# A change to a kernel

A Trainium2 kernel in raw Bass for eight cores. Each change is traced through the code before it is run; then its result is given, and at the end why.

## The inputs

From the reference program:

~~~python
kernel_name = 'mk_xattn_ffn_d2_seqx_r4_7e9017'
~~~

The reference program's inputs, by name, type and shape, before any split over the cores:

~~~text
x: float32 [16, 512, 256]
ctx_1024: float32 [16, 64, 256]
mask_Bx1xSxS2_fk0: float32 [16, 1, 512, 64]
mask_Bx1xSxS2_ik1: int32 [16, 1, 512, 64]
L0_xattn_Wq: float32 [256, 256]
L0_xattn_bq: float32 [256]
L0_xattn_Wk: float32 [256, 256]
L0_xattn_bk: float32 [256]
L0_xattn_Wv: float32 [256, 256]
L0_xattn_bv: float32 [256]
L0_xattn_Wo: float32 [256, 256]
L0_xattn_bo: float32 [256]
L0_ffn_w_gate: float32 [768, 256]
L0_ffn_w_up: float32 [768, 256]
L0_ffn_w_down: float32 [256, 768]
L1_xattn_Wo: float32 [256, 256]
L1_xattn_bo: float32 [256]
L1_ffn_gate_w: float32 [16, 256]
L1_ffn_e_bias: float32 [16]
L1_ffn_gate_proj: float32 [16, 128, 256]
L1_ffn_up_proj: float32 [16, 128, 256]
L1_ffn_down_proj: float32 [16, 256, 128]
L1_ffn_shared_gate_w: float32 [128, 256]
L1_ffn_shared_up_w: float32 [128, 256]
L1_ffn_shared_down_w: float32 [256, 128]
~~~

## The kernel

This version passes the check below. Parts that the changes do not touch are left out, as marked.

~~~python
import math
from contextlib import ExitStack
import concourse.bass as bass
from concourse import mybir
P = 128
F32, F16, BF16 = mybir.dt.float32, mybir.dt.float16, mybir.dt.bfloat16
I32, I16, U16, U32 = mybir.dt.int32, mybir.dt.int16, mybir.dt.uint16, mybir.dt.uint32
ALU, ACT, AX = mybir.AluOpType, mybir.ActivationFunctionType, mybir.AxisListType
RMAX = bass.bass_isa.ReduceOp.max
B, S, D = 16, 512, 256
CORES = 8
OWN = B // CORES
NT_OWN = OWN * S // P
KEYS, HEADS, HD = 64, 16, 16
NT = B * S // P
TPB = S // P
KC = D // P
HPP = P // HD
HPG = HPP // 2
GROUP = P // 2
PAIRS = HEADS // 2
VC = HD + 1
FF = 768
NI = FF // P
QB = 32
NE, INTER = 16, 128
GROUPS, PER_GROUP, TOPK_GROUP, TOP_K, SCALING = 4, 4, 2, 4, 2.5
WS = 64.0
# ... lines 29 to 34 stand in the diff
    shape = list(a.shape)
    shape[axis] = n
    return a.to_broadcast(shape)
LAGS = ((0, 1, 2, 3, 4, 5, 6, 7, 8, 9, 10, 11, 12), (0, 1, 1, 2, 3, 3, 4, 5, 6, 7, 8, 9, 10))
PAIR_AT = tuple(PAIRS // KC * m + HPG // 2 * e + i for e in range(2) for m in range(KC) for i in range(HPG // 2))
class Tiles:
    def __init__(self, count, unroll, depth):
        self.count, self.unroll, self.depth = count, unroll, depth
    def run(self, eng, step):
        for n in range(self.count + self.depth):
            step(n // self.unroll, n % self.unroll, lambda lag, n=n: 0 <= n - lag < self.count)
# ... lines 46 to 58 left out
class Stage:
    cleared = []
# ... lines 61 to 65 left out
    def __exit__(self, *a):
        for sem in self.sems:
            self.nc.gpsimd.sem_clear(sem)
        for sem in Stage.cleared:
            self.nc.release_semaphore(sem)
        Stage.cleared = self.sems
# ... lines 72 to 74 left out
    def sem(self, name):
        self.sems.append(self.nc.alloc_semaphore(f"{self.name}_{name}"))
        return self.sems[-1]
def constants(nc, g):
    with Stage(nc, "const") as st:
        zeroed = st.sem("zeroed")
        written = st.sem("written")
        with nc.Block() as block:
            @block.gpsimd
            def _(pool):
# ... lines 85 to 87 left out
                nc.gpsimd.affine_select(out=g.ident32[:, :], in_=g.ident32[:, :], compare_op=ALU.not_equal,
                                        fill=1.0, base=0, pattern=[[-1, P]], channel_multiplier=1).then_inc(written, 1)
                nc.gpsimd.affine_select(out=g.row_head[:, :, :], in_=g.row_head[:, :, :], compare_op=ALU.is_ge,
                                        fill=0.0, base=0, pattern=[[-HD, HPP], [0, KEYS]],
                                        channel_multiplier=1).then_inc(written, 1)
                pool.wait_ge(written, 2)
                nc.gpsimd.affine_select(out=g.row_head[:, :, :], in_=g.row_head[:, :, :], compare_op=ALU.is_ge,
                                        fill=0.0, base=HD - 1, pattern=[[HD, HPP], [0, KEYS]],
                                        channel_multiplier=-1).then_inc(written, 1)
            @block.vector
            def _(dve):
# ... lines 99 to 102 left out
                nc.vector.tensor_tensor(g.head_mask[:, :, :], g.row_head[:, 0:HPG], g.row_head[:, HPG:HPP], ALU.add)
                nc.vector.tensor_tensor(g.head_col[:, :], g.row_head[:, 0:HPG, 0], g.row_head[:, HPG:HPP, 0], ALU.add)
def finish_stats(nc, eng, g, side, sems, nt):
    steps, var_ready, std_ready, done = sems
    if side == "act":
        eng.wait_ge(var_ready, 1)
        nc.scalar.activation(g.rstd[:, 0:nt], g.var[:, 0:nt], ACT.Sqrt).then_inc(std_ready, 1)
        return
    chain = Chain(eng, steps)
    even_m, even_v = g.stats[:, 0:nt, 1], g.stats[:, 0:nt, 2]
    odd_m, odd_v = g.stats[:, 0:nt, 4], g.stats[:, 0:nt, 5]
    chain(nc.vector.tensor_tensor(g.mean[:, 0:nt], even_m, odd_m, ALU.add))
    chain(nc.vector.tensor_scalar(g.mean[:, 0:nt], g.mean[:, 0:nt], 0.5, None, ALU.mult))
    chain(nc.vector.tensor_tensor(g.var[:, 0:nt], even_m, odd_m, ALU.subtract))
    chain(nc.vector.tensor_tensor(g.var[:, 0:nt], g.var[:, 0:nt], g.var[:, 0:nt], ALU.mult))
    chain(nc.vector.tensor_scalar(g.var[:, 0:nt], g.var[:, 0:nt], 0.25, EPS, ALU.mult, ALU.add))
    chain(nc.vector.tensor_tensor(g.rstd[:, 0:nt], even_v, odd_v, ALU.add))
    chain(nc.vector.tensor_scalar(g.rstd[:, 0:nt], g.rstd[:, 0:nt], 1.0 / D, None, ALU.mult))
    nc.vector.tensor_tensor(g.var[:, 0:nt], g.var[:, 0:nt], g.rstd[:, 0:nt], ALU.add).then_inc(var_ready, 1)
    eng.wait_ge(std_ready, 1)
    chain(nc.vector.reciprocal(g.rstd[:, 0:nt], g.rstd[:, 0:nt]))
    nc.vector.scalar_tensor_tensor(g.shift[:, 0:nt], g.mean[:, 0:nt], -1.0, g.rstd[:, 0:nt], ALU.mult, ALU.mult).then_inc(done, 1)
def attention_prep(nc, g, io, layer, kbd, vbd, wq, wo):
    NB = B if layer == 0 else OWN
    EARLY = 4
    with Stage(nc, f"prep{layer}") as st:
# ... lines 129 to 145 left out
        sems = (st.sem("stat_steps"), st.sem("var_ready"), st.sem("std_ready"), st.sem("rstd_ready"))
# ... lines 147 to 159 left out
        with nc.Block() as block:
# ... lines 161 to 203 left out
            def _(act):
# ... lines 205 to 209 left out
                if layer == 0:
                    for h in range(KC):
                        for c in range(2):
# ... lines 213 to 215 left out
                            nc.scalar.activation(k_parts[:, 0, h, 512 * c:512 * (c + 1)], ps[:, n], ACT.Identity,
                                                 bias=key_bias[:, h:h + 1], scale=1.0 / WS).then_inc(k_hi, 1)
                if layer == 1:
                    act.wait_ge(split_hi, 1)
                for h in range(KC):
                    if layer == 0:
                        act.wait_ge(k_hi, 2 * h + 2)
                    for head in range(HPG):
                        nc.scalar.activation(kbd[:, 0, :, h, head, :], k_parts[:, 0, h, :].rearrange("p (b k) -> p b k", b=NB), ACT.Copy,
                                             scale=g.head_col[:, head:head + 1])
                if layer == 0:
                    act.wait_ge(ones_set, 2)
                    for b in range(B):
                        act.wait_ge(v_product, b + 1)
                        for e in range(2):
                            rows = slice(KEYS * e, KEYS * (e + 1))
                            nc.scalar.activation(vbd[rows, b, :, VC * e:VC * e + HD],
                                                 ps[rows, 4 + b % 4, 0:PAIRS * HD].rearrange("p (a d) -> p a d", d=HD),
                                                 ACT.Copy, scale=1.0 / WS).then_inc(v_stored, 1)
# ... lines 235 to 264 left out
            def _(dve):
# ... lines 266 to 272 left out
                def stats_of(b):
                    dve.wait_ge(x_loaded[b], 16)
                    for t in range(TPB):
                        last = nc.vector.bn_stats(g.stats[:, TPB * b + t, :], g.res[:, TPB * b + t, :])
# ... lines 277 to 285 left out
                if layer == 0:
# ... lines 287 to 290 left out
                    for n in range(2 * KC):
# ... lines 292 to 294 left out
                        nc.vector.tensor_scalar(raw, ps[:, n], 1.0 / WS, key_bias[:, h:h + 1], ALU.mult, ALU.add).then_inc(k_lo, 1)
# ... lines 296 to 310 left out
def attention(nc, g, io, layer, res, kbd, vbd, wq, wo):
    LN, HT, QP, SC, MX, EX, PT, AV, NORM, OT, OUT, RES, BN = LAGS[layer]
    NB = B if layer == 0 else OWN
    pipe = Tiles(NB * TPB, TPB, BN)
    with Stage(nc, f"attn{layer}") as st:
# ... lines 316 to 324 left out
        if layer == 0:
            q_parts = st.sb("q_parts", [P, 2, 2, KC, P], F16)
            fill = st.sb("fill", [P, HEADS, KEYS], F32)
            mask = st.sb("mask", [P, TPB, KEYS], F32)
        else:
            mask = st.sb("mask", [P, TPB, KEYS], I32)
            mask_fill = st.sb("mask_fill", [P, TPB, KEYS], BF16)
        mask_loaded = [st.sem(f"mask_loaded{t}") for t in range(TPB)]
        s = {k: st.sem(k) for k in (
            "normed", "h_t", "h_hi", "h_lo", "q", "q_hi", "q_lo", "scores", "mask_used", "fill", "filled", "max",
            "shifted", "exp", "p_t", "p_t_out", "av", "recip", "heads", "o_t", "o_hi", "o_lo", "projected",
            "y", "residual", "stats", "stored")}
# ... lines 337 to 345 left out
        with nc.Block() as block:
            @block.sync
            def _(sp):
# ... lines 349 to 351 left out
                LATE = -(-BN // TPB) + 1
                def load_masks(c):
                    for t in range(TPB):
                        sp.wait_ge(s["mask_used" if layer == 0 else "fill"], (c - 1) * TPB + t + 1)
# ... lines 356 to 368 left out
            def _(pool):
                def step(r, j, live):
                    n = TPB * r + j
                    if live(RES):
                        u = n - RES
                        pool.wait_ge(s["y"], u + 1)
                        nc.gpsimd.tensor_tensor(res[:, u, :], res[:, u, :], y[:, (j - RES) % 2], ALU.add).then_inc(s["residual"], 1)
                    if layer == 0 and live(SC):
                        u, slot = n - SC, (j - SC) % 4
                        pool.wait_ge(s["fill"], u + 1)
                        nc.gpsimd.tensor_tensor(probs[:, slot], probs[:, slot], fill[:, :, :], ALU.add).then_inc(s["filled"], 1)
# ... lines 380 to 386 left out
            def _(pe):
                def step(r, j, live):
# ... lines 389 to 407 left out
                    if live(OT):
                        u, slot = n - OT, (j - OT) % 2
                        pe.wait_ge(s["heads"], u + 1)
                        wait(pe, s["o_lo"], u)
# ... lines 412 to 416 left out
                    if live(SC):
                        u = n - SC
                        batch = r + (j - SC) // TPB
                        pe.wait_ge(s["q_lo" if layer == 0 else "h_lo"], u + 1)
                        wait(pe, s["mask_used" if layer == 0 else "shifted"], u)
                        q = q_parts[:, (j - SC) % 2] if layer == 0 else h_parts[:, (j - SC) % 4]
                        if layer == 1:
                            pe.wait_ge(s["fill"], u + 1)
                            for e in range(2):
                                nc.tensor.matmul(ps[:, 1 + e, :], g.identb[:, :], bc(mask_fill[:, (j - SC) % 4], 1, HPP), start=True, stop=False)
# ... lines 427 to 453 left out
                    if live(OUT):
                        u, slot = n - OUT, (j - OUT) % 2
                        pe.wait_ge(s["o_lo"], min(u + 1 + OUT - OT, NB * TPB) if layer == 0 else u + 1)
# ... lines 457 to 465 left out
            def _(act):
                def step(r, j, live):
# ... lines 468 to 485 left out
                    if live(OT):
# ... lines 487 to 489 left out
                        nc.scalar.copy(o_parts[:, slot, 0], ps_o[:, :, :]).then_inc(s["o_hi"], 1)
                    if live(LN):
                        u, slot = n, j % 2
                        wait(act, s["h_t"], u - 1)
                        nc.scalar.activation(normed[:, slot], res[:, u, :], ACT.Identity, bias=g.shift[:, u:u + 1],
                                             scale=g.rstd[:, u:u + 1]).then_inc(s["normed"], 1)
                    if live(EX):
                        u, slot = n - EX, (j - EX) % 4
                        act.wait_ge(s["shifted"], u + 1)
                        nc.scalar.activation(probs[:, slot], probs[:, slot], ACT.Exp, scale=exp_scale).then_inc(s["exp"], 1)
# ... lines 500 to 508 left out
            def _(dve):
                def step(r, j, live):
# ... lines 511 to 515 left out
                    if layer == 1 and live(LN):
# ... lines 517 to 519 left out
                        nc.vector.tensor_scalar(mask_fill[:, slot], mask[:, slot], 0.0, -1e20, ALU.is_equal,
                                                ALU.mult).then_inc(s["fill"], 1)
# ... lines 522 to 531 left out
                    if live(OT):
                        u, slot = n - OT, (j - OT) % 2
                        dve.wait_ge(s["o_hi"], u + 1)
                        nc.vector.tensor_tensor(o_parts[:, slot, 1], ps_o[:, :, :], o_parts[:, slot, 0], ALU.subtract).then_inc(s["o_lo"], 1)
                    if layer == 0 and live(QP):
                        u, slot = n - QP, (j - QP) % 2
                        dve.wait_ge(s["q_hi"], u + 1)
                        for m in range(KC):
                            last = nc.vector.scalar_tensor_tensor(q_parts[:, slot, 1, m], ps_q[:, m], g.query_bias[:, m:m + 1],
                                                                  q_parts[:, slot, 0, m], ALU.add, ALU.subtract)
                        last.then_inc(s["q_lo"], 1)
                    if live(SC):
                        u, slot = n - SC, (j - SC) % 4
# ... lines 545 to 547 left out
                        if layer == 0:
                            batch = r + (j - SC) // TPB
# ... lines 550 to 553 left out
                    if live(SC):
                        u, slot = n - SC, (j - SC) % 4
                        t = probs[:, slot]
                        if layer == 0:
                            dve.wait_ge(s["mask_used"], u + 1)
                            wait(dve, s["filled"], u)
                            nc.vector.tensor_scalar(fill[:, :, :], t, 0.0, -1e9 / exp_scale, ALU.is_equal, ALU.mult).then_inc(s["fill"], 1)
# ... lines 561 to 564 left out
                    if live(BN):
                        u = n - BN
                        dve.wait_ge(s["residual"], u + 1)
                        nc.vector.bn_stats(g.stats[:, u, :], res[:, u, :])
# ... lines 569 to 574 left out
PAIR_I = NI // 2
# ... lines 576 to 595 left out
def dequantise(nc, chain, raw, ratio, w_int, block_max, block_step, block_inv, done):
# ... lines 597 to 602 left out
    nc.vector.tensor_tensor(ratio.rearrange("p (b q) -> p b q", q=QB), w_int[:, :].rearrange("p (b q) -> p b q", q=QB),
                            bc(block_step[:, :], 2, QB), ALU.mult).then_inc(done, 1)
    chain.wait_for(done)
# ... lines 606 to 608 left out
        at = FF * which + P * (2 * pair + e)
# ... lines 610 to 633 left out
def ffn_in(nc, g, io, w_gu, w_d, scratch, x, own_gate, own_up):
# ... lines 635 to 637 left out
    at = 4 * WCOLS
# ... lines 639 to 655 left out
    with Stage(nc, "ffn_in") as st:
# ... lines 657 to 669 left out
        rows = st.sb("rows", [P, METRICS], I32)
# ... lines 671 to 690 left out
        fall_back = st.sb("fall_back", [P, 1], I32)
        full_peaks = st.sb("full_peaks", [P, 2, NC * PAIR_I], F32)
        sems = (st.sem("stat_steps"), st.sem("var_ready"), st.sem("std_ready"), st.sem("rstd_ready"))
        raw_loaded = [st.sem(f"raw_loaded{n}") for n in range(3)]
        cand_loaded = g.cand_loaded
        s = {k: st.sem(k) for k in (
            "lane", "steps", "dequantised", "w_hi", "w_lo", "squared", "w_t", "w_stored", "applied", "spilled", "h_t", "h16",
# ... lines 698 to 702 left out
        f = {k: st.sem(f"full_{k}") for k in (
            "rounded", "h_t", "h_hi", "h_lo", "unit", "raw_peak", "gate_int", "sig", "sig_int", "value", "up", "peak", "row_unit",
            "all_unit", "scaled", "row_value", "all_value", "row_product", "all_product", "steps")}
# ... lines 706 to 714 left out
        with nc.Block() as block:
# ... lines 716 to 728 left out
            def _(pool):
                nc.gpsimd.iota(lane[:, :], pattern=[[0, 1]], base=0, channel_multiplier=1,
                               allow_small_or_imprecise_dtypes=True).then_inc(s["lane"], 1)
                def apply(n):
                    for u in range(STEP * n, STEP * (n + 1)):
                        last = nc.gpsimd.tensor_scalar(g.res[:, u, :], g.res[:, u, :], g.rstd[:, u:u + 1],
                                                       g.shift[:, u:u + 1], ALU.mult, ALU.add)
# ... lines 736 to 775 left out
            def _(pe):
# ... lines 777 to 824 left out
                def turn_rows(rows_of, done):
# ... lines 826 to 828 left out
                    last.then_inc(done, 1)
# ... lines 830 to 872 left out
            def _(act):
# ... lines 874 to 886 left out
                for n in range(STEPS):
                    for j in range(STEP):
# ... lines 889 to 893 left out
                        nc.scalar.activation(x[:, n % 2, j, GATE:UP + 1, :].rearrange("p m n -> p (m n)"), banks, ACT.Abs,
                                             scale=1.0 / WS)
                        nc.scalar.activation(x[:, n % 2, j, GATED], banks[:, 0:FF], ACT.Silu, scale=1.0 / WS).then_inc(s["silu"], 1)
# ... lines 897 to 910 left out
                def integers(out, of, done):
                    nc.scalar.activation(out, of, ACT.Identity, bias=col(g, ROUND), scale=col(g, INV_H)).then_inc(done, 1)
                def high_part(out, done):
                    nc.scalar.activation(out, h_banks, ACT.Identity, bias=col(g, UNROUND)).then_inc(done, 1)
# ... lines 915 to 942 left out
                def own_gates(unit):
                    slot = 2 * (2 * unit % SLOTS)
                    act.wait_ge(s["own_unit"], 2 * unit + 1)
                    nc.scalar.activation(own_gate[:, unit], g.psum[:, slot:slot + 2, :], ACT.Identity, scale=col(g, K_G)).then_inc(s["own_gate"], 1)
                def own_sigs(unit):
# ... lines 948 to 950 left out
                    nc.scalar.activation(own_sig[:, :, :], own_gate[:, unit], ACT.Sigmoid, scale=col(g, S_G)).then_inc(s["own_sig"], 1)
                    act.wait_ge(s["own_sig"], unit + 1)
                    nc.scalar.activation(own_sig_int[:, unit], own_sig[:, :, :], ACT.Copy, scale=65536.0).then_inc(s["own_sig_int"], 1)
                for n, cols in enumerate((slice(P, 2 * P), slice(2 * P, 3 * P))):
                    nc.scalar.activation(gate_int[:, n], cand_gate[:, :, cols], ACT.Identity, scale=col(g, K_G)).then_inc(s["cand_gate"], 1)
# ... lines 956 to 960 left out
                    nc.scalar.activation(cand_gate[:, :, 0:P], gate_int[:, n], ACT.Sigmoid, scale=col(g, S_G)).then_inc(s["cand_sig"], 1)
                    act.wait_ge(s["cand_sig"], n + 1)
                    nc.scalar.activation(sig_int[:, n], cand_gate[:, :, 0:P], ACT.Copy, scale=65536.0).then_inc(s["cand_sig_int"], 1)
# ... lines 964 to 969 left out
                with act.If(wanted > 0):
                    visit = 0
                    gates = 0
                    for n in range(len(FULL)):
# ... lines 974 to 992 left out
                        nc.scalar.activation(place, g.psum[:, slot:slot + 2, :], ACT.Identity, scale=col(g, K_G)).then_inc(f["gate_int"], 1)
                        act.wait_ge(f["gate_int"], gates)
                        nc.scalar.activation(own_sig[:, :, :], place, ACT.Sigmoid, scale=col(g, S_G)).then_inc(f["sig"], 1)
                        act.wait_ge(f["sig"], gates)
                        nc.scalar.activation(own_sig_int[:, 0], own_sig[:, :, :], ACT.Copy, scale=65536.0).then_inc(f["sig_int"], 1)
            @block.vector
            def _(dve):
                finish_stats(nc, dve, g, "dve", sems, NT)
                chain = Chain(dve, s["steps"])
# ... lines 1002 to 1006 left out
                for t in range(2):
                    dve.wait_ge(s["squared"], t + 1)
                    nc.vector.tensor_reduce(row_norm[:, t, :], raw[:, t].rearrange("p (i d) -> p i d", d=D), AX.X, ALU.add)
# ... lines 1010 to 1061 left out
                nc.vector.tensor_scalar(rows[:, :], index[:, :, 0], float(P), lane[:, :], ALU.mult, ALU.add).then_inc(s["rows"], 1)
# ... lines 1063 to 1068 left out
                def low_part(out, hi, done):
                    nc.vector.scalar_tensor_tensor(out, h_banks, MAGIC, hi, ALU.subtract, ALU.subtract).then_inc(done, 1)
# ... lines 1071 to 1104 left out
                chain(nc.vector.tensor_scalar(near[:, :], norm[:, :], 0.0216 / WS, 2e-7, ALU.mult, ALU.add))
                chain(nc.vector.tensor_scalar(exact[:, GATE:UP + 1], g.scal[:, M_G:M_U + 1], col(g, S_H), None, ALU.mult))
                chain(nc.vector.scalar_tensor_tensor(slack[:, GATE:UP + 1], exact[:, GATE:UP + 1], 6.2e-4, near[:, :], ALU.mult, ALU.add))
# ... lines 1108 to 1111 left out
                chain(nc.vector.scalar_tensor_tensor(near[:, 0:1], near[:, 0:1], 1.1, near[:, 1:2], ALU.mult, ALU.add))
# ... lines 1113 to 1120 left out
                chain(nc.vector.scalar_tensor_tensor(slack[:, GATED:GATED + 1], exact[:, GATED:GATED + 1], 1e-3, near[:, 0:1], ALU.mult, ALU.add))
                chain(nc.vector.scalar_tensor_tensor(near[:, 0:1], exact[:, GATED:GATED + 1], 2e-5, slack[:, GATED:GATED + 1], ALU.mult, ALU.add))
                chain(nc.vector.tensor_scalar(near[:, 1:2], exact[:, GATED:GATED + 1], near[:, 0:1], slack[:, UP:UP + 1], ALU.add, ALU.mult))
                chain(nc.vector.scalar_tensor_tensor(near[:, 0:1], near[:, 0:1], exact[:, UP:UP + 1], near[:, 1:2], ALU.mult, ALU.add))
# ... lines 1125 to 1130 left out
                chain(nc.vector.scalar_tensor_tensor(slack[:, PROD:PROD + 1], exact[:, PROD:PROD + 1], 6e-4, near[:, 0:1], ALU.mult, ALU.add))
                chain(nc.vector.tensor_tensor(floor[:, :], floor[:, :], slack[:, :], ALU.add))
# ... lines 1133 to 1140 left out
                with dve.If(wanted > 0):
                    again = Chain(dve, f["steps"])
# ... lines 1143 to 1191 left out
                    dve.wait_ge(f["all_product"], 1)
                    output_scales(again, nc, g)
class Region:
    def __init__(self, words):
        self.words, self.at = words, 0
    def take(self, dt, *shape):
        size = math.prod(shape) * (2 if dt in (F32, I32) else 1)
        part = self.words[:, self.at:self.at + size]
        self.at += size
        assert self.at <= self.words.shape[1]
# ... lines 1202 to 1224 stand in the diff
    T, CHUNKS, PAIR_T = NT_OWN, OWN, TPB // 2
    WN = 2 * KC * INTER + D
    EXPERTS, WBUF, RAWBUF, PBUF, DOWN_LAG = NE + 1, 3, 3, 3, 2
    UNITS = EXPERTS * OWN
    ORDER = [(x, c) for c in range(OWN) for x in range(2)] + [(x, c) for x in range(2, EXPERTS) for c in range(OWN)]
    LATEST = [max(n for n in range(UNITS) if ORDER[n][0] == x) for x in range(EXPERTS)]
    BEFORE = [max([k for k in range(n) if ORDER[k][1] == ORDER[n][1]], default=-1) for n in range(UNITS)]
    CTX_HI, WO_HI, KBD_HI, GATE_HI = 1, 2, 3, 4
    CTX_LO, WO_LO, GATE_LO = 1, 2, 3
    FAR = 3e38
    ABSENT_OWN = -FAR
    pad = NE + TOP_K
    o_int = spare.take(I16, OWN * PAIR_I, 2, S)
# ... lines 1238 to 1252 left out
    with Stage(nc, "tail") as st:
# ... lines 1254 to 1258 left out
        mask = st.sb("mask", [P, T, KEYS], I32)
# ... lines 1260 to 1267 left out
        gate_raw = st.sb("gate_raw", [P, KC, NE], F32)
        gate_parts = st.sb("gate_parts", [P, 2, KC, NE], F16)
        e_bias = st.sb("e_bias", [P, NE], F32)
        scores = st.sb("scores", [P, T, NE], F32)
        padded = st.sb("padded", [P, T, pad], F32)
        left = st.sb("left", [P, T, pad], F32)
        best = st.sb("best", [P, T, 8], F32)
        earlier = st.sb("earlier", [P, GROUPS, GROUPS], F32)
        wins = st.sb("wins", [P, T, GROUPS, GROUPS], F32)
        equal = st.sb("equal", [P, T, GROUPS, GROUPS], F32)
        high = st.sb("high", [P, T, GROUPS, 2], F32)
        low = st.sb("low", [P, T, GROUPS, 2], F32)
        group_sum = st.sb("group_sum", [P, T, GROUPS], F32)
        second = st.sb("second", [P, T, GROUPS], F32)
        group_rank = st.sb("group_rank", [P, T, GROUPS], F32)
        total = st.sb("total", [P, T], F32)
        expert_w = st.sb("expert_w", [P, EXPERTS, T], F32)
        choice = padded[:, :, 0:NE]
        x1_loaded = [st.sem(f"x1_loaded{c}") for c in range(OWN)]
# ... lines 1287 to 1293 stand in the diff
            "routed_act", "routed_pool", "r_t", "r_hi", "r_lo", "logits", "e_logits", "steps", "w_hi", "first_lo", "w_lo", "gate_up", "gated",
            "inner", "hi", "lo", "moe_down", "summed", "final")}
        ps = g.psum
        ps_h = ps[:, 0, 0:D].rearrange("p (k n) -> p k n", k=KC)
        ps_s = ps[:, 1:3, :].rearrange("p a (h k) -> p (a h) k", k=KEYS)
        ps_p = ps[:, 3:5, :].rearrange("p a (r q) -> p (a r) q", q=P)
        ps_v = ps[:, 5, 0:PAIRS * 2 * VC].rearrange("p (h c) -> p h c", c=VC)
        ps_o = ps[:, 6, 0:D].rearrange("p (k n) -> p k n", k=KC)
        ps_y = ps[:, 7, 0:D]
        ps_r = [ps[:, 2 + n, :].rearrange("p (k t q) -> p k t q", k=KC, t=2) for n in range(PAIR_T)]
        def live(n, lag):
            return 0 <= n - lag < T
        def of_chunk(c):
            return slice(c * TPB, (c + 1) * TPB)
        with nc.Block() as block:
            @block.sync
            def _(sp):
# ... lines 1311 to 1321 left out
                sp.dma_start(e_bias[:, :], io["moe_e_bias"].rearrange("(a n) -> a n", a=1).to_broadcast([P, NE])).then_inc(loaded["gate"], 16)
# ... lines 1323 to 1326 left out
                    if old < RAWBUF:
                        sp.wait_ge(s["first_lo"], 2 * (old + 1))
                    else:
                        sp.wait_ge(s["w_lo"], old - RAWBUF + 1)
                    sp.dma_start(raw[:, x % RAWBUF], io["expert_cols"][x]).then_inc(raw_loaded[x % RAWBUF], 16)
                for u in range(T):
                    sp.wait_ge(s["final"], u + 1)
                    c, t = divmod(u, TPB)
                    sp.dma_start(io["out"][c].rearrange("(t p) d -> t p d", p=P)[t], res[:, u, :]).then_inc(g.out_stored, 16)
                sp.wait_ge(s["bias_placed"], 16)
# ... lines 1337 to 1358 stand in the diff
                        pool.wait_ge(s["r_t"], (c - 1) * PAIR_T + t // 2 + 1)
                    u = c * TPB + t
                    nc.gpsimd.tensor_scalar(routed[:, t, :], res[:, u, :], g.rstd[:, u:u + 1], g.shift[:, u:u + 1],
                                            ALU.mult, ALU.add).then_inc(s["routed_pool"], 1)
                for x in range(WBUF):
                    pool.wait_ge(s["w_hi"], x + 1)
                    nc.gpsimd.tensor_scalar(raw[:, x], raw[:, x], WS, None, ALU.mult).then_inc(s["first_lo"], 1)
                    pool.wait_ge(s["first_lo"], 2 * x + 1)
                    nc.gpsimd.tensor_tensor(w[:, x, 1], raw[:, x], w[:, x, 0], ALU.subtract).then_inc(s["first_lo"], 1)
                for u in range(T):
                    pool.wait_ge(s["y"], u + 1)
                    nc.gpsimd.tensor_tensor(res[:, u, :], res[:, u, :], y[:, u % 2], ALU.add).then_inc(s["residual"], 1)
# ... lines 1371 to 1376 left out
            def _(pe):
                for c in range(OWN):
                    for n in range(PAIR_I):
                        pe.wait_ge(s["o_lo"], PAIR_I * c + n + 1)
# ... lines 1381 to 1386 left out
                    last.then_inc(s["down"], 1)
                for n in range(T + OUT):
                    if live(n, HT):
# ... lines 1390 to 1393 left out
                        else:
                            pe.wait_ge(s["x2"], 1)
# ... lines 1396 to 1406 left out
                    if live(n, SC):
                        u = n - SC
                        if u:
                            pe.wait_ge(s["shifted"], u)
                        else:
                            pe.wait_ge(s["fill"], 1)
# ... lines 1413 to 1424 left out
                    if live(n, PT):
                        u = n - PT
                        pe.wait_ge(s["exp"], u + 1)
                        if u == 0:
                            pe.wait_ge(s["x2"], 2)
# ... lines 1430 to 1471 left out
                def logits(c):
# ... lines 1473 to 1475 left out
                    for t in range(TPB):
                        u = c * TPB + t
                        for k in range(KC):
                            for i, (a, b) in enumerate(PASSES):
                                last = nc.tensor.matmul(ps[:, 4 + c, NE * t:NE * (t + 1)], h_t[:, a, k, u * P:(u + 1) * P], gate_parts[:, b, k],
# ... lines 1481 to 1499 left out
                def down(u):
# ... lines 1501 to 1516 left out
                for u in range(1, UNITS + DOWN_LAG):
                    if u < UNITS:
                        gate_up(u)
                    if u >= DOWN_LAG:
                        down(u - DOWN_LAG)
            @block.scalar
            def _(act):
                def o_high(u):
                    act.wait_ge(s["o_int"], u + 1)
                    nc.scalar.copy(o_parts[:, u, 0], o_int[:, u]).then_inc(s["o_hi"], 1)
# ... lines 1527 to 1540 left out
                for m in range(KC):
                    for head in range(HPG):
                        last = nc.scalar.activation(kbd[:, 0, :, m, head, :], ctx_parts[:, 0, m, :].rearrange("p (b k) -> p b k", b=OWN), ACT.Copy,
                                                    scale=g.head_col[:, head:head + 1])
                last.then_inc(s["prep_hi"], 1)
                o_high(4)
                o_high(5)
                for x in range(WBUF):
                    split(x)
                act.wait_ge(loaded["gate"], 32)
                nc.scalar.mul(gate_parts[:, 0], gate_raw[:, :, :], WS).then_inc(s["prep_hi"], 1)
                def normalise(c, t):
                    act.wait_ge(s["stats"], OWN + c + 1)
                    if c:
                        act.wait_ge(s["r_t"], (c - 1) * PAIR_T + t // 2 + 1)
# ... lines 1556 to 1571 stand in the diff
                        if u >= 2:
                            act.wait_ge(s["residual"], u - 1)
                        nc.scalar.mul(y[:, u % 2], ps_y, 1.0 / WS).then_inc(s["y"], 1)
                    if live(n, HT):
                        u = n - HT
                        act.wait_ge(s["h_t"], u + 1)
                        if u >= 4:
                            act.wait_ge(s["scores"], u - 3)
                        nc.scalar.copy(h_parts[:, u % 4, 0], ps_h[:, :, :]).then_inc(s["h_hi"], 1)
                    if live(n, OT):
# ... lines 1582 to 1586 left out
                    if live(n, 0):
                        u = n
                        act.wait_ge(s["stats"], u // TPB + 1)
                        if u >= 2:
                            act.wait_ge(s["h_t"], u - 1)
                        nc.scalar.activation(normed[:, u % 2], res[:, u, :], ACT.Identity, bias=g.shift[:, u:u + 1],
                                             scale=g.rstd[:, u:u + 1]).then_inc(s["normed"], 1)
                    if live(n, EX):
                        u = n - EX
                        act.wait_ge(s["shifted"], u + 1)
                        nc.scalar.activation(probs[:, u % 4], probs[:, u % 4], ACT.Exp, scale=1.0 / 16.0).then_inc(s["exp"], 1)
                    if live(n, PT):
                        u = n - PT
                        if u >= 2:
                            act.wait_ge(s["av"], u - 1)
                        for half in range(2):
# ... lines 1603 to 1610 stand in the diff
                def high(c):
                    for half in range(PAIR_T):
                        act.wait_ge(s["r_t"], PAIR_T * c + half + 1)
                        at = (c * TPB + 2 * half) * P
                        nc.scalar.copy(h_t[:, 0, :, at:at + 2 * P], ps_r[half].rearrange("p k t q -> p k (t q)")).then_inc(s["r_hi"], 1)
                def odds(c):
                    act.wait_ge(s["logits"], c + 1)
                    nc.scalar.activation(scores[:, of_chunk(c), :].rearrange("p t e -> p (t e)"), ps[:, 4 + c, 0:TPB * NE], ACT.Exp,
                                         scale=-1.0 / WS).then_inc(s["e_logits"], 1)
                def gate(u):
                    act.wait_ge(s["gate_up"], u + 1)
                    if u >= 2:
                        act.wait_ge(s["inner"], u - 1)
                    nc.scalar.activation(gated[:, u % 2], ps[:, 2 * (u % 2), :], ACT.Silu, scale=1.0 / WS).then_inc(s["gated"], 1)
                def high_of(u):
                    act.wait_ge(s["inner"], u + 1)
                    if u >= PBUF:
# ... lines 1628 to 1634 stand in the diff
                high(1)
                odds(1)
                for u in range(UNITS):
                    x = ORDER[u][0]
                    gate(u)
                    if u == LATEST[x] and WBUF <= x + 2 < EXPERTS:
                        split(x + 2)
                    high_of(u)
            @block.vector
            def _(dve):
                steps = Chain(dve, s["stat_steps"])
                def o_low(u):
                    dve.wait_ge(s["o_hi"], u + 1)
                    nc.vector.tensor_tensor(o_parts[:, u, 1], o_int[:, u], o_parts[:, u, 0], ALU.subtract).then_inc(s["o_lo"], 1)
                for u in range(OWN * PAIR_I):
                    nc.vector.scalar_tensor_tensor(o_int[:, u], own_gate[:, u], col(g, K_O), own_up[:, u], ALU.mult, ALU.mult).then_inc(s["o_int"], 1)
                    if u == 2:
                        dve.wait_ge(s["prep_hi"], CTX_HI)
                        nc.vector.tensor_tensor(ctx_parts[:, 1], ctx_t[:, :, :], ctx_parts[:, 0], ALU.subtract).then_inc(s["prep_lo"], 1)
                    if u:
                        o_low(u - 1)
                o_low(OWN * PAIR_I - 1)
                def residual(c):
                    dve.wait_ge(s["down"], c + 1)
                    dve.wait_ge(x1_loaded[c], 16)
                    nc.vector.scalar_tensor_tensor(res[:, of_chunk(c), :], ps[:, TPB * c:TPB * (c + 1), 0:D], col(g, K_OUT), x1[:, c],
                                                   ALU.mult, ALU.add).then_inc(s["x2"], 1)
                    dve.wait_ge(s["x2"], c + 1)
# ... lines 1663 to 1684 stand in the diff
                    nc.vector.tensor_copy(vbd[rows, :, :, VC * e:VC * e + HD],
                                          ctx_dup[rows].rearrange("p b (a e d) -> p b e a d", e=2, d=HD)[:, :, e]).then_inc(s["vbd"], 1)
                dve.wait_ge(s["prep_hi"], GATE_HI)
                nc.vector.scalar_tensor_tensor(gate_parts[:, 1], gate_raw[:, :, :], WS, gate_parts[:, 0], ALU.mult,
                                               ALU.subtract).then_inc(s["prep_lo"], 1)
                for n in range(T + BN):
                    if live(n, NORM):
                        u = n - NORM
                        dve.wait_ge(s["av"], u + 1)
                        nc.vector.reciprocal(row_sum[:, u % 2], ps_v[:, :, HD]).then_inc(s["recip"], 1)
# ... lines 1695 to 1706 left out
                                                bc(row_sum[:, u % 2], 2, HD), ALU.mult).then_inc(s["heads"], 1)
                    if live(n, OT):
                        u = n - OT
                        dve.wait_ge(s["a_hi"], u + 1)
                        nc.vector.tensor_tensor(a_parts[:, u % 2, 1], ps_o[:, :, :], a_parts[:, u % 2, 0], ALU.subtract).then_inc(s["a_lo"], 1)
                    if live(n, SC):
                        u = n - SC
                        dve.wait_ge(s["scores"], u + 1)
                        if u >= 4:
                            dve.wait_ge(s["p_t"], 2 * (u - 3))
# ... lines 1717 to 1734 stand in the diff
                        at = (c * TPB + 2 * half) * P
# ... lines 1736 to 1743 stand in the diff
                tt = nc.vector.tensor_tensor
                def choices():
                    dve.wait_ge(s["e_logits"], 2)
                    chain(nc.vector.tensor_scalar(scores[:, :, :], scores[:, :, :], 1.0, FAR, ALU.add, ALU.min))
                    chain(nc.vector.reciprocal(scores[:, :, :], scores[:, :, :]))
                    chain(tt(choice, scores[:, :, :], bc(e_bias[:, :], 1, T), ALU.add))
                    quads = choice.rearrange("p t (g a b) -> p t g a b", a=2, b=2)
                    tt(high[:, :, :, :], quads[:, :, :, :, 0], quads[:, :, :, :, 1], ALU.max)
                    chain(tt(low[:, :, :, :], quads[:, :, :, :, 0], quads[:, :, :, :, 1], ALU.min))
                    sums, seconds = group_sum[:, :, :], second[:, :, :]
# ... lines 1754 to 1757 left out
                    chain(tt(sums, sums, seconds, ALU.add))
                def groups():
                    others = group_sum[:, :, :].unsqueeze(2).to_broadcast([P, T, GROUPS, GROUPS])
                    this = group_sum[:, :, :].unsqueeze(3).to_broadcast([P, T, GROUPS, GROUPS])
                    tt(wins[:, :, :, :], others, this, ALU.is_gt)
                    chain(tt(equal[:, :, :, :], others, this, ALU.is_equal))
                    dve.wait_ge(s["cleared"], 7)
                    chain(tt(equal[:, :, :, :], equal[:, :, :, :], bc(earlier[:, :, :], 1, T), ALU.mult))
                    chain(tt(wins[:, :, :, :], wins[:, :, :, :], equal[:, :, :, :], ALU.add))
                    chain(nc.vector.tensor_reduce(group_rank[:, :, :], wins[:, :, :, :], AX.X, ALU.add))
                    chain(nc.vector.tensor_scalar(group_rank[:, :, :], group_rank[:, :, :], float(TOPK_GROUP), None, ALU.is_lt))
                    by_group = choice.rearrange("p t (g a) -> p t g a", g=GROUPS)
                    chain(tt(by_group, by_group, bc(group_rank[:, :, :], 3, PER_GROUP), ALU.mult))
                    chain(nc.vector.tensor_scalar(choice, choice, 0.0, None, ALU.add))
                def top():
                    for t in range(T):
# ... lines 1774 to 1780 stand in the diff
                def weights():
                    chain(tt(left[:, :, 0:NE], left[:, :, 0:NE], choice, ALU.not_equal))
                    chain(tt(scores[:, :, :], scores[:, :, :], left[:, :, 0:NE], ALU.mult))
                    chain(nc.vector.tensor_reduce(total[:, :], scores[:, :, :], AX.X, ALU.add))
                    chain(nc.vector.tensor_scalar(total[:, :], total[:, :], 1e-20, None, ALU.add))
                    chain(nc.vector.reciprocal(total[:, :], total[:, :]))
                    chain(nc.vector.tensor_scalar(total[:, :], total[:, :], SCALING / WS, None, ALU.mult))
                    chain(tt(expert_w[:, 1:, :], scores[:, :, :].rearrange("p t e -> p e t"), bc(total[:, :], 1, NE), ALU.mult))
                def split(x):
                    dve.wait_ge(s["w_hi"], x + 1)
                    nc.vector.scalar_tensor_tensor(w[:, x % WBUF, 1], raw[:, x % RAWBUF], WS, w[:, x % WBUF, 0], ALU.mult,
                                                   ALU.subtract).then_inc(s["w_lo"], 1)
                def gather(u):
# ... lines 1794 to 1797 left out
                    for t in range(TPB):
                        tile = c * TPB + t
                        last = nc.vector.scalar_tensor_tensor(
                            res[:, tile, :], ps[:, 4 + 2 * (u % 2) + t // 2, D * (t % 2):D * (t % 2 + 1)],
                            expert_w[:, x, tile:tile + 1], res[:, tile, :], ALU.mult, ALU.add)
# ... lines 1803 to 1831 left out
def build(nc, io):
    Stage.cleared = []
    with ExitStack() as ctx:
# ... lines 1835 to 1846 left out
        g.stats = sb("stats", [P, NT, 6], F32)
        g.mean = sb("mean", [P, NT], F32)
        g.var = sb("var", [P, NT], F32)
        g.rstd = sb("rstd", [P, NT], F32)
        g.shift = sb("shift", [P, NT], F32)
# ... lines 1852 to 1874 left out
def arrays_of(inputs, core):
# ... lines 1876 to 1892 left out
    ins = np.stack([gates, ups], 1).reshape(NE + 1, 2, INTER, KC, P).transpose(0, 4, 1, 3, 2)
    out["expert_cols"] = np.concatenate([ins.reshape(NE + 1, P, 2 * KC * INTER), downs.transpose(0, 2, 1)], 2)
# ... lines 1895 to 1913 left out
~~~

## The check

Each version is built for the chip and then run in the instruction-level simulator with its race detector on. The run must end, and the outputs must be finite and agree with the reference within bounds. A version can fail by a data race, a semaphore race, a deadlock, NaN or inf, wrong values, a read of memory that it has not written, or a refusal by the build. The simulator fills memory that was never written with NaN and refuses most reads of bytes that still belong to an earlier tile. The race detector takes semaphore waits and drains, with what follows from them, as order. Queue order serves between TensorE's matmuls and transposes, except in the row-tile case below; on another engine it does not order a compute instruction's write after an earlier compute instruction's read, whatever the distance. It also counts as data races, when nothing orders them, two engines on one PSUM bank and 32-partition quadrant, reads included; two matmuls from different row tiles of one tiling mode into one bank and quadrant; and two Pool instructions in which different Q7 cores both read or both write the same 16 partitions, the cores being counted from each operand's start partition. A wait on an engine's compute instruction covers its earlier compute instructions. Most reads of SBUF or PSUM bytes last written under another tensor's name are refused, padding included.

## Change 1, to the kernel above

~~~diff
--- before.py
+++ after.py
@@ -29,6 +29,7 @@
 QMAX = 32767.0
 MAGIC = 1.5 * 2 ** 23
 EPS = 1e-5
+ROOT_SEED = 0x5f3759df
 PASSES = ((0, 0), (0, 1), (1, 0))
 def bc(ap, axis, n):
     a = ap.unsqueeze(axis)
@@ -1202,23 +1203,23 @@
         names = "abcdef"[:len(shape)]
         part = part if dt == F16 else part.bitcast(dt)
         return part.rearrange(f"p ({' '.join(names)}) -> p {' '.join(names)}", **dict(zip(names, shape)))
-def stats_var(nc, chain, g, tiles, done):
+def finish_tiles(nc, chain, g, tiles, done):
     even_m, even_v = g.stats[:, tiles, 1], g.stats[:, tiles, 2]
     odd_m, odd_v = g.stats[:, tiles, 4], g.stats[:, tiles, 5]
-    mean, var, shift = g.mean[:, tiles], g.var[:, tiles], g.shift[:, tiles]
+    mean, var, rstd, shift = g.mean[:, tiles], g.var[:, tiles], g.rstd[:, tiles], g.shift[:, tiles]
     nc.vector.tensor_tensor(mean, even_m, odd_m, ALU.add)
     nc.vector.tensor_tensor(shift, even_m, odd_m, ALU.subtract)
     chain(nc.vector.tensor_tensor(var, even_v, odd_v, ALU.add))
     nc.vector.tensor_scalar(mean, mean, 0.5, None, ALU.mult)
     chain(nc.vector.tensor_tensor(shift, shift, shift, ALU.mult))
     chain(nc.vector.scalar_tensor_tensor(var, shift, D / 4.0, var, ALU.mult, ALU.add))
-    nc.vector.tensor_scalar(var, var, 1.0 / D, EPS, ALU.mult, ALU.add).then_inc(done, 1)
-def stats_rstd(nc, chain, g, tiles, done):
-    mean, var, rstd, shift = g.mean[:, tiles], g.var[:, tiles], g.rstd[:, tiles], g.shift[:, tiles]
-    chain(nc.vector.tensor_tensor(shift, rstd, rstd, ALU.mult))
-    chain(nc.vector.tensor_tensor(shift, shift, var, ALU.mult))
-    chain(nc.vector.tensor_scalar(shift, shift, -0.5, 1.5, ALU.mult, ALU.add))
-    chain(nc.vector.tensor_tensor(rstd, rstd, shift, ALU.mult))
+    chain(nc.vector.tensor_scalar(var, var, 1.0 / D, EPS, ALU.mult, ALU.add))
+    chain(nc.vector.tensor_scalar(rstd.bitcast(I32), var.bitcast(I32), 1, None, ALU.logical_shift_right))
+    chain(nc.vector.tensor_scalar(rstd.bitcast(I32), rstd.bitcast(I32), -1, ROOT_SEED, ALU.mult, ALU.add))
+    for n in range(3):
+        chain(nc.vector.tensor_tensor(shift, rstd, rstd, ALU.mult))
+        chain(nc.vector.scalar_tensor_tensor(shift, shift, -0.5, var, ALU.mult, ALU.mult))
+        chain(nc.vector.scalar_tensor_tensor(rstd, shift, 1.5, rstd, ALU.add, ALU.mult))
     nc.vector.scalar_tensor_tensor(shift, mean, -1.0, rstd, ALU.mult, ALU.mult).then_inc(done, 1)
 def tail(nc, g, io, w_d, own_gate, own_up, wo, res, spare, more):
     HT, SC, EX, PT, AV, NORM, OT, OUT, RES, BN = 1, 2, 3, 4, 5, 6, 7, 8, 9, 10
@@ -1287,7 +1288,7 @@
         raw_loaded = [st.sem(f"raw_loaded{n}") for n in range(RAWBUF)]
         loaded = {k: st.sem(f"loaded_{k}") for k in ("ctx", "w", "bias", "ctx_dup", "mask", "gate")}
         s = {k: st.sem(k) for k in (
-            "o_int", "o_hi", "o_lo", "down", "x2", "stat_steps", "var", "log", "power", "stats",
+            "o_int", "o_hi", "o_lo", "down", "x2", "stat_steps", "stats",
             "prep_hi", "prep_lo", "cleared", "bias_split", "bias_placed", "vbd",
             "kbd_lo", "fill", "normed", "h_t", "h_hi", "h_lo", "scores", "max", "shifted", "exp", "p_t", "p_t_out", "av",
             "recip", "heads", "a_t", "a_hi", "a_lo", "projected", "y", "residual",
@@ -1337,22 +1338,21 @@
                 sp.wait_ge(g.out_stored, 16 * T)
             @block.gpsimd
             def _(pool):
+                nc.gpsimd.memset(earlier[:, :, :], 1.0).then_inc(s["cleared"], 1)
                 nc.gpsimd.memset(g.bias_rows[:, 0, :], 0.0).then_inc(s["cleared"], 1)
                 nc.gpsimd.memset(vbd[:, :, :, :], 0.0).then_inc(s["cleared"], 1)
-                pool.wait_ge(s["cleared"], 2)
+                nc.gpsimd.memset(padded[:, :, NE:], ABSENT_OWN).then_inc(s["cleared"], 1)
+                pool.wait_ge(s["cleared"], 4)
                 for e in range(2):
                     ones = e * VC + HD
                     nc.gpsimd.memset(vbd[KEYS * e:KEYS * (e + 1), :, :, ones:ones + 1], 1.0).then_inc(s["cleared"], 1)
-                pool.wait_ge(s["cleared"], 4)
+                pool.wait_ge(s["cleared"], 6)
+                nc.gpsimd.affine_select(out=earlier[:, :, :], in_=earlier[:, :, :], compare_op=ALU.is_gt, fill=0.0, base=0,
+                                        pattern=[[1, GROUPS], [-1, GROUPS]], channel_multiplier=0).then_inc(s["cleared"], 1)
                 pool.wait_ge(s["prep_lo"], CTX_LO)
                 for m in range(KC):
                     keys = bc(ctx_parts[:, 1, m, :].rearrange("p (b k) -> p b k", b=OWN), 2, HPG)
                     nc.gpsimd.tensor_tensor(kbd[:, 1, :, m], keys, bc(g.head_mask[:, :, :], 1, OWN), ALU.mult).then_inc(s["kbd_lo"], 1)
-                nc.gpsimd.memset(padded[:, :, NE:], ABSENT_OWN).then_inc(s["cleared"], 1)
-                nc.gpsimd.memset(earlier[:, :, :], 1.0).then_inc(s["cleared"], 1)
-                pool.wait_ge(s["cleared"], 6)
-                nc.gpsimd.affine_select(out=earlier[:, :, :], in_=earlier[:, :, :], compare_op=ALU.is_gt, fill=0.0, base=0,
-                                        pattern=[[1, GROUPS], [-1, GROUPS]], channel_multiplier=0).then_inc(s["cleared"], 1)
                 def normalise(c, t):
                     pool.wait_ge(s["stats"], OWN + c + 1)
                     if c:
@@ -1556,16 +1556,7 @@
                     u = c * TPB + t
                     nc.scalar.activation(routed[:, t, :], res[:, u, :], ACT.Identity, bias=g.shift[:, u:u + 1],
                                          scale=g.rstd[:, u:u + 1]).then_inc(s["routed_act"], 1)
-                def power(n):
-                    act.wait_ge(s["var"], n + 1)
-                    tiles = of_chunk(n % OWN)
-                    nc.scalar.activation(g.rstd[:, tiles], g.var[:, tiles], ACT.Ln).then_inc(s["log"], 1)
-                    act.wait_ge(s["log"], n + 1)
-                    nc.scalar.activation(g.rstd[:, tiles], g.rstd[:, tiles], ACT.Exp, scale=-0.5).then_inc(s["power"], 1)
-                power(0)
                 for n in range(T + RES):
-                    if n == SC:
-                        power(1)
                     if live(n, RES):
                         u = n - RES
                         act.wait_ge(s["projected"], u + 1)
@@ -1603,8 +1594,6 @@
                             pairs = slice(PAIRS // 2 * half, PAIRS // 2 * (half + 1))
                             act.wait_ge(s["p_t"], 2 * u + half + 1)
                             nc.scalar.copy(probs_t[:, u % 2, pairs], ps_p[:, pairs]).then_inc(s["p_t_out"], 1)
-                    if n == BN + TPB - 1:
-                        power(OWN)
                     if n == RES + TPB + 2:
                         normalise(0, 2)
                         normalise(0, 3)
@@ -1628,7 +1617,6 @@
                         act.wait_ge(s["moe_down"], u - PBUF + 1)
                     nc.scalar.copy(parts[:, u % PBUF, 0], inner[:, u % 2]).then_inc(s["hi"], 1)
                 high(0)
-                power(OWN + 1)
                 odds(0)
                 normalise(1, 2)
                 normalise(1, 3)
@@ -1663,22 +1651,18 @@
                     for t in range(TPB):
                         last = nc.vector.bn_stats(g.stats[:, c * TPB + t, :], res[:, c * TPB + t, :])
                     steps(last)
-                    stats_var(nc, steps, g, of_chunk(c), s["var"])
-                def scale_rows(c):
-                    dve.wait_ge(s["power"], c + 1)
-                    stats_rstd(nc, steps, g, of_chunk(c), s["stats"])
+                    finish_tiles(nc, steps, g, of_chunk(c), s["stats"])
                 residual(0)
                 dve.wait_ge(loaded["bias"], 16)
-                dve.wait_ge(s["cleared"], 1)
+                dve.wait_ge(s["cleared"], 2)
                 nc.vector.tensor_scalar(g.bias_rows[0:1, 0], bias_raw[:, :], WS, None, ALU.mult).then_inc(s["bias_split"], 1)
-                scale_rows(0)
                 dve.wait_ge(s["bias_split"], 1)
                 nc.vector.scalar_tensor_tensor(bias_low[:, :], bias_raw[:, :], WS, g.bias_rows[0:1, 0], ALU.mult, ALU.subtract).then_inc(s["bias_split"], 1)
                 dve.wait_ge(loaded["mask"], 16)
                 nc.vector.tensor_scalar(mask_fill[:, :, :], mask[:, :, :], 0.0, -1e20, ALU.is_equal, ALU.mult).then_inc(s["fill"], 1)
                 dve.wait_ge(s["prep_hi"], WO_HI)
                 nc.vector.scalar_tensor_tensor(wo[:, 1], w_raw[:, :, :], WS, wo[:, 0], ALU.mult, ALU.subtract).then_inc(s["prep_lo"], 1)
-                dve.wait_ge(s["cleared"], 4)
+                dve.wait_ge(s["cleared"], 6)
                 dve.wait_ge(loaded["ctx_dup"], 32)
                 for e in range(2):
                     rows = slice(KEYS * e, KEYS * (e + 1))
@@ -1717,18 +1701,13 @@
                         nc.vector.tensor_reduce(row_max[:, u % 4], ps_s[:, :, :], AX.X, ALU.max).then_inc(s["max"], 1)
                         dve.wait_ge(s["max"], u + 1)
                         nc.vector.tensor_tensor(probs[:, u % 4], ps_s[:, :, :], bc(row_max[:, u % 4], 2, KEYS), ALU.subtract).then_inc(s["shifted"], 1)
-                    if n == SC:
-                        scale_rows(1)
                     if live(n, BN):
                         u = n - BN
                         dve.wait_ge(s["residual"], u + 1)
                         last = nc.vector.bn_stats(g.stats[:, u, :], res[:, u, :])
                         if u % TPB == TPB - 1:
                             steps(last)
-                            stats_var(nc, steps, g, of_chunk(u // TPB), s["var"])
-                    if n == BN + TPB:
-                        dve.wait_ge(s["power"], OWN + 1)
-                        stats_rstd(nc, steps, g, of_chunk(0), s["stats"])
+                            finish_tiles(nc, steps, g, of_chunk(u // TPB), s["stats"])
                 def low_part(c):
                     for half in range(PAIR_T):
                         dve.wait_ge(s["r_hi"], PAIR_T * c + half + 1)
@@ -1736,8 +1715,6 @@
                         nc.vector.tensor_tensor(h_t[:, 1, :, at:at + 2 * P], ps_r[half].rearrange("p k t q -> p k (t q)"),
                                                 h_t[:, 0, :, at:at + 2 * P], ALU.subtract).then_inc(s["r_lo"], 1)
                 low_part(0)
-                dve.wait_ge(s["power"], OWN + 2)
-                stats_rstd(nc, steps, g, of_chunk(1), s["stats"])
                 low_part(1)
                 nc.vector.memset(expert_w[:, 0:1, :], 1.0 / WS)
                 chain = Chain(dve, s["steps"])
@@ -1774,7 +1751,7 @@
                         last = nc.vector.max(best[:, t, :], choice[:, t, :])
                     chain(last)
                     chain(nc.vector.memset(best[:, :, TOP_K:], ABSENT_OWN))
-                    dve.wait_ge(s["cleared"], 5)
+                    dve.wait_ge(s["cleared"], 4)
                     for t in range(T):
                         last = nc.vector.match_replace(left[:, t, :], best[:, t, :], padded[:, t, :], ABSENT_OWN)
                     chain(last)
~~~

### Trace

1. Hunks in order.
- A constant `ROOT_SEED` is added.
- `stats_var` and `stats_rstd` become one DVE routine, `finish_tiles`, over `g.stats`, `g.mean`, `g.var`, `g.rstd`, `g.shift`.
- Semaphores `var`, `log`, `power` leave the list.
- Pool's memsets of `earlier` and `padded` move to the front; `cleared` is renumbered.
- ACT loses `power` (Ln, then Exp) and its four calls.
- DVE loses `scale_rows`; `cleared` waits change 1→2, 4→6, 5→4. Both late `stats_rstd` calls go, so statistics of both chunks finish inside the `BN` loop.

2. Is the arithmetic right? `var` ends as (shift²·D/4 + even_v + odd_v)/D + EPS, as before. The seed is `var` shifted right by one bit, then ROOT_SEED − i. The Trainium skill's VectorE operand page says logical shifts are exact on the 32-bit lane, and that other arithmetic is fp32. So ROOT_SEED − i, near 1.6e9, is rounded to about 64 or 128 units, which is about 1e-5 of a 2^23 mantissa. That is far below the seed's own error of about 3.4 %. Each Newton trip computes `shift` = rstd², then (shift·−0.5)·var, then (shift+1.5)·rstd. The relative error goes 3.4e-2, about 1.7e-3, about 5e-6, then fp32 rounding. EPS keeps `var` positive, so the shifted word is a positive integer and ROOT_SEED − i is a positive float pattern. The values hold.

3. Are the operands legal? All are SBUF fp32 slices `[128, 4]`. `bitcast(I32)` keeps four bytes, and `Region.take` already bitcasts slices. The shift has int32 in and out with immediate 1. The next instruction has integer immediates −1 and 0x5f3759df with arithmetic ops. How the builder encodes a Python integer immediate is not printed; an fp32 encoding keeps the meaning, by step 2. The name behind the bytes stays the same tensor. No refusal follows from a printed line.

4. Do DVE's own reads follow its writes? `mean` and `shift` are issued without a chain, and the third instruction is chained. A wait on it covers the earlier two. `mean*0.5` is then unchained, with the chained `shift*shift` behind it. Every later instruction is chained, through the third `rstd`. The last one reads `mean` and `rstd`, both behind waits, and increments `stats`. The `steps(last)` before the call covers the `bn_stats` writes. No gap.

5. Does `stats` keep its count? `residual(0)` gives 1. The call of `residual(1)` is not printed; the old code had `scale_rows(1)` wait for `power` 2, hence `var` 2, so that call comes no later than that point at n = 2. It gives 2. The BN loop gives 3 at n = 13 (u = 3) and 4 at n = 17 (u = 7, the last trip of range(18)). ACT's `normed` waits `u // TPB + 1` are 1 and 2; `normalise(c, …)` on ACT and Pool waits 3 and 4. All are met, and DVE no longer waits on ACT for any of them.

6. Can DVE overwrite `g.rstd` or `g.shift` while ACT still reads them for `normed`? At n = 13 DVE has waited `residual` ≥ 4. Pool issued that after `y` ≥ 4, and ACT issued `y` for u = 3 at n = 11, after `normed` for u = 0..3. The reads are covered. At n = 17 `residual` ≥ 8 covers u = 4..7 likewise. Readers of chunk 0's routed rows use columns 0:4, disjoint from 4:8.

7. Pool's new order counts `cleared` as follows: `earlier` 1, `bias_rows` 2, `vbd` 3, `padded` 4, ones 5 and 6, affine_select 7. DVE needs `bias_rows` at 2, `vbd` with its ones at 6, the `padded` tail at 4 and `earlier` at 7. Each wait matches. Each Q7 core is FIFO and an instruction completes once all cores are done, so the increments come in order from one engine.

8. Are there clashes between Q7 cores? The ones memset for e = 1 starts at partition 64, so its cores 0–3 write partitions that cores 4–7 wrote in the full memsets. The wait for 4 stands between. The affine_select starts at partition 0 again, and the wait for 6 stands before it. The e = 0 and e = 1 memsets touch different halves. `choice` is columns 0:NE of `padded`, disjoint from the memset's columns NE:. This closes.

9. What did the removed waits order besides statistics? The wait for `power` 1 put DVE behind ACT's preparation, but the later reads wait explicitly: `prep_hi` WO_HI and GATE_HI. The waits at n = 2 and 14 guarded no printed DVE access: the SC, NORM and OT blocks wait on `scores`, `av` and `a_hi`.

10. The fourth `stats` increment used to come after `low_part(0)`; now it comes before. Could PE then write chunk 1's transposes into `ps_r[0]` (bank 2) while DVE's `low_part(0)` still reads that bank? Pool's `normalise(1, t)` can now run before `low_part(0)` ends, so the old shield is gone. PE's transposes for the routed rows are in lines left out, so other evidence is needed. ACT runs `high(0)`, `odds(0)`, then `normalise(1, 2)` and `(1, 3)`. `odds(0)` waits `logits` ≥ 1. Those matmuls read `h_t[:, 1]` through PASSES, the bytes `low_part(0)` writes. So chunk 1's second pair (bank 3) reaches PE only after DVE's reads of chunk 0.

11. The first pair (bank 2) takes its rows from Pool, if Pool's share is tiles 0 and 1. PE must issue `logits(0)` before chunk 1's second pair, or the earlier version would have deadlocked: that pair needs ACT rows issued after `odds(0)`. If both of chunk 1's pairs are turned together, `logits(0)` and its wait for the low part stand before bank 2 is written. Only PE code that turns the first pair ahead of `logits(0)`, without a wait on `r_lo`, would collide. The printed lines do not show such code; this remains a residual risk.

12. Are other banks exposed by the earlier `stats` values? Chunk 0's first pair may enter bank 2 after `stats` 3 at n = 13; DVE's last `ps_s` read is u = 7 at n = 9, earlier on DVE. Bank 3 waits on ACT rows from n = 15, after ACT's last `ps_p` copy at n = 11. `odds(0)` on bank 4 and `odds(1)` on bank 5 follow logits that need DVE's low parts, hence every `ps_v` read.

13. Is a deadlock possible? ACT loses waits on `var` and DVE loses waits on `power`; no wait on another engine is added in their place. Pool's early memsets wait only on Pool. All printed uses of the dropped names are removed.

14. The riskiest new access is PE's write of bank 2 for chunk 1 against `low_part(0)`; `act.wait_ge(s["logits"], c + 1)` in `odds`, ahead of `normalise(1, 2)`, fixes PE's order closely enough. Next is the encoding of the integer immediates. No certain fault was found, so the forecast is a pass.

Verdict before the run: it passes the check (chance of passing: 83 in 100).

### Result

The version passed the check. It also gave the right result on a Trainium2 chip.

## Why change 1 passed

A near version failed with a data race:

~~~text
RaceCondition: Serialization hazard (Pool instruction with Q7 core 4 writing SBUF partitions 64-79 then Pool instruction with Q7 core 0 writing SBUF partitions 64-79): the earlier instruction is Pool instruction #294 and engine Pool is only synchronized with Pool instructions through #293 when the current instruction issues; two Q7 cores both reading, or both writing, the same 16 SBUF partitions at the same time can corrupt data and hang the Pool engine (seen on trn2 hardware). Make the Pool engine wait for the earlier instruction's completion before it issues the current one.
Earlier instruction:
[cut]
~~~

From that version to this one:

~~~diff
--- before.py
+++ after.py
@@ -1343,9 +1343,9 @@
                 nc.gpsimd.memset(vbd[:, :, :, :], 0.0).then_inc(s["cleared"], 1)
                 nc.gpsimd.memset(padded[:, :, NE:], ABSENT_OWN).then_inc(s["cleared"], 1)
-                pool.wait_ge(s["cleared"], 3)
+                pool.wait_ge(s["cleared"], 4)
                 for e in range(2):
                     ones = e * VC + HD
                     nc.gpsimd.memset(vbd[KEYS * e:KEYS * (e + 1), :, :, ones:ones + 1], 1.0).then_inc(s["cleared"], 1)
-                pool.wait_ge(s["cleared"], 1)
+                pool.wait_ge(s["cleared"], 6)
                 nc.gpsimd.affine_select(out=earlier[:, :, :], in_=earlier[:, :, :], compare_op=ALU.is_gt, fill=0.0, base=0,
                                         pattern=[[1, GROUPS], [-1, GROUPS]], channel_multiplier=0).then_inc(s["cleared"], 1)
~~~

The easiest place to break is Pool's run of memsets now at the front. The rule is from the check and the message: two Pool instructions whose different Q7 cores write the same 16 partitions need a completion wait, cores being counted from each operand's start partition.

Four memsets start at partition 0; on `earlier`, `vbd` and `padded`, which span 128 partitions, core 4 writes 64-79. The ones memset for `e = 1` starts at `KEYS * e` = 64, so core 0 writes 64-79. Different tensors do not help. The four bring `cleared` to 4, and `pool.wait_ge(s["cleared"], 4)` covers the last, on `padded`.

The near version waited for 3, one short. Its message, core 4 then core 0 on 64-79, with #294 pending and Pool synchronised through #293, fits that: a wait for 3 reaches the third memset, on `vbd` (#293), and leaves the fourth, on `padded` (#294), pending. The cut message does not name the tensors.

The other differing line covers the reverse order: the `e = 1` memset's core 0, then the `affine_select` on `earlier`, whose core 4 writes 64-79. A wait for 1 was already met by the first memset and added no order; `pool.wait_ge(s["cleared"], 6)` waits for both ones memsets. That second clash was not run alone.

The trace in hindsight. Step 8 decided it: it placed core 0 of the `e = 1` memset on partitions that core 4 had written and found both waits. Step 7's counts, 4, 6 and 7, recount correctly.

Step 6 is false in "ACT issued `y` for u = 3 at n = 11": `u = n - RES` with RES = 9 gives n = 12. `normed` for u = 0..3 is issued at n = 0..3, so its conclusion stands. Step 2 is false in putting ROOT_SEED − i "near 1.6e9": that is ROOT_SEED itself, and the difference is about 1.06e9 for `var` near 1. The rounding of 64 or 128 units, and so the conclusion, stands.

Steps 5, 10 and 11 rested on left-out lines: the `residual(1)` call and PE's transposes. Step 3 left the encoding of the integer immediates open. The pass settles, for this build, the doubts over the immediates and bank 2; the right result on the chip agrees.

To carry over. When Pool instructions are moved or added ahead of one whose operand starts at another partition, recount the semaphore and check that the wait covers the very last earlier instruction whose cores, counted from its own start, touch those partitions, whatever the tensor.
